# Forcing the run through the general path of a two-layer graph attention kernel

A Trainium2 kernel in raw Bass, reviewed for correctness before it was run.

## The reference

~~~python
import numpy as np
import jax
import jax.numpy as jnp
def _softmax(x, axis=-1):
    return jax.nn.softmax(x, axis=axis)
def _gelu(x):
    return jax.nn.gelu(x, approximate=True)
def _silu(x):
    return jax.nn.silu(x)
def _sigmoid(x):
    return jax.nn.sigmoid(x)
def _layernorm(x, axis=-1, eps=1e-05):
    m = jnp.mean(x, axis=axis, keepdims=True)
    v = jnp.var(x, axis=axis, keepdims=True)
    return (x - m) / jnp.sqrt(v + eps)
def _scatter_add(tgt, idx, src, axis=0):
    return tgt.at[idx].add(src)
def _segment_sum(src, seg, n):
    return jax.ops.segment_sum(src, seg, n)
kernel_name = 'mk_adj_resnorm_d2_adj_r2_a6fed8'
def setup_inputs(seed: int=0):
    np.random.seed(seed)
    _w = jnp.asarray
    def _rec_inputs():
        import jax
        import jax.numpy as jnp
        _gk = jax.random.key(seed)
        x = -0.0005207 + 1.001 * jax.random.normal(jax.random.fold_in(_gk, 1), (4096, 128), jnp.float32)
        _a = jax.random.bernoulli(jax.random.fold_in(_gk, 2), 0.000976562, (4096, 4096))
        _a = jnp.logical_or(_a, jnp.swapaxes(_a, -1, -2))
        _a = jnp.logical_or(_a, jnp.eye(4096, dtype=bool))
        adj = _a.astype(jnp.int32)
        return (x, adj)
    x, adj = _rec_inputs()
    def _L0_gnn_setup():
        import jax, jax.numpy as jnp
        import numpy as np
        N = 4096
        D_IN = 128
        D_HID = 128
        D_OUT = 128
        key = jax.random.key(seed)
        k_x, k_a, k_q, k_k, k_v = jax.random.split(key, 5)
        X = jax.random.normal(k_x, (N, D_IN), dtype=jnp.float32)
        A = jax.random.randint(k_a, (N, N), 0, 2, dtype=jnp.int32)
        A = A * (1 - jnp.eye(N, dtype=jnp.int32))
        Wq = jax.random.normal(k_q, (D_IN, D_HID), dtype=jnp.float32) / 10.0
        Wk = jax.random.normal(k_k, (D_IN, D_HID), dtype=jnp.float32) / 10.0
        Wv = jax.random.normal(k_v, (D_IN, D_OUT), dtype=jnp.float32) / 10.0
        return {'X': X, 'A': A, 'Wq': Wq, 'Wk': Wk, 'Wv': Wv}
    _L0_gnn_all = _L0_gnn_setup()
    _L0_gnn_in = {k: v for k, v in _L0_gnn_all.items() if k in ('Wq', 'Wk', 'Wv')}
    del _L0_gnn_all
    def _L1_gnn_setup():
        import jax, jax.numpy as jnp
        import numpy as np
        N = 4096
        D_IN = 128
        D_OUT = 128
        NEG_INF = -9000000000000000.0
        key = jax.random.key(seed)
        k1, k2, k3, k4 = jax.random.split(key, 4)
        node_features = jax.random.normal(k1, (N, D_IN), dtype=jnp.float32)
        adjacency_matrix = jax.random.randint(k2, (N, N), 0, 2, dtype=jnp.int32)
        W = jax.random.normal(k3, (D_OUT, D_IN), dtype=jnp.float32) / np.sqrt(D_IN)
        b_W = jnp.zeros((D_OUT,), dtype=jnp.float32)
        a_vec = jax.random.normal(k4, (2 * D_OUT,), dtype=jnp.float32) / np.sqrt(2 * D_OUT)
        b_a = jnp.zeros((1,), dtype=jnp.float32)
        return {'node_features': node_features, 'adjacency_matrix': adjacency_matrix, 'W': W, 'b_W': b_W, 'a_vec': a_vec, 'b_a': b_a}
    _L1_gnn_all = _L1_gnn_setup()
    _L1_gnn_in = {k: v for k, v in _L1_gnn_all.items() if k in ('W', 'b_W', 'a_vec', 'b_a')}
    del _L1_gnn_all
    return {'x': x, 'adj': adj, 'L0_gnn_Wq': _L0_gnn_in['Wq'], 'L0_gnn_Wk': _L0_gnn_in['Wk'], 'L0_gnn_Wv': _L0_gnn_in['Wv'], 'L1_gnn_W': _L1_gnn_in['W'], 'L1_gnn_b_W': _L1_gnn_in['b_W'], 'L1_gnn_a_vec': _L1_gnn_in['a_vec'], 'L1_gnn_b_a': _L1_gnn_in['b_a']}
def reference(x, adj, L0_gnn_Wq, L0_gnn_Wk, L0_gnn_Wv, L1_gnn_W, L1_gnn_b_W, L1_gnn_a_vec, L1_gnn_b_a):
    import jax
    import jax.numpy as jnp
    def _L0_gnn_ref(X, A, Wq, Wk, Wv):
        import jax, jax.numpy as jnp
        import numpy as np
        N = 4096
        D_IN = 128
        D_HID = 128
        D_OUT = 128
        n = A.shape[0]
        Af = A.astype(X.dtype) + jnp.eye(n, dtype=X.dtype)
        Q = X @ Wq
        K = X @ Wk
        V = X @ Wv
        S = Q @ K.T
        mask = jnp.nan_to_num(-jnp.inf * (1.0 - Af), nan=0.0)
        P = jax.nn.softmax(S + mask, axis=1)
        return P @ V
    def _L1_gnn_ref(node_features, adjacency_matrix, W, b_W, a_vec, b_a):
        import jax, jax.numpy as jnp
        import numpy as np
        N = 4096
        D_IN = 128
        D_OUT = 128
        NEG_INF = -9000000000000000.0
        h = node_features @ W.T + b_W
        a1, a2 = (a_vec[:D_OUT], a_vec[D_OUT:])
        e = (h @ a1)[:, None] + (h @ a2)[None, :] + b_a[0]
        e = jnp.where(e > 0, e, 0.2 * e)
        scores = jnp.where(adjacency_matrix > 0, e, jnp.float32(NEG_INF))
        attention = jax.nn.softmax(scores, axis=1)
        h_prime = attention @ h
        return h_prime
    x = _layernorm(x + _L0_gnn_ref(x, adj, L0_gnn_Wq, L0_gnn_Wk, L0_gnn_Wv), axis=-1)
    x = _layernorm(x + _L1_gnn_ref(x, adj, L1_gnn_W, L1_gnn_b_W, L1_gnn_a_vec, L1_gnn_b_a), axis=-1)
    return x
_drawn_inputs = setup_inputs
def setup_inputs(seed=0):
    import zlib
    import numpy as np
    out = dict(_drawn_inputs(seed))
    spreads = {'L1_gnn_b_W': (0.0, 0.1)}
    factors = {}
    for name, (base, spread) in spreads.items():
        noise = np.random.default_rng([zlib.crc32(name.encode()), seed]).standard_normal(out[name].shape)
        drawn = base * np.exp(spread * noise) if base else spread * noise
        out[name] = jnp.asarray(drawn.astype(out[name].dtype))
    for name, factor in factors.items():
        out[name] = (out[name] * factor).astype(out[name].dtype)
    return out
~~~

## The kernel before

This version passed the check below.

Parts that the change does not touch are left out, as marked.

~~~python
from contextlib import ExitStack
import numpy as np
import concourse.bass as bass
from concourse import mybir
F32 = mybir.dt.float32
F16 = mybir.dt.float16
I32 = mybir.dt.int32
U32 = mybir.dt.uint32
U16 = mybir.dt.uint16
ALU = mybir.AluOpType
ACT = mybir.ActivationFunctionType
AX = mybir.AxisListType.X
AXY = mybir.AxisListType.XY
P = 128
EPS = 1e-5
SLOPE = 0.2
LIMIT = 60.0
FLT_MAX = float(np.finfo(np.float32).max)
NEG = 9e15
def graph_layers(nc, x, adj, Wq, Wk, Wv, W, b, a_vec, b_a, out, force_general=False):
    N, D = x.shape
    assert D == P and N % 512 == 0
    T = N // P
    Q = 4
    GW = Q * P
    G = N // GW
    PAIRS = T // 2
    CHUNKS = 4
    CW = N // CHUNKS
    PPC = PAIRS // CHUNKS
    NA = 4
    NE = 4
    AHEAD = 2
    assert PAIRS % NA == 0 and PAIRS % NE == 0
    FIN = 7
    FT = 8
    M0_READY, U_READY, W2_READY = 4, 11, 16
    EXT_READY, DIAG_READY, BIASES = 6, 8, 13
    CHECKS_READY = 9
# ... lines 40 to 47 left out
    with ExitStack() as ctx:
        def sb(name, shape, dt=F32):
            return ctx.enter_context(nc.sbuf_tensor(name, shape, dt))
        def sem(name):
            return ctx.enter_context(nc.semaphore(name))
        bank = [ctx.enter_context(nc.psum_tensor(f"bank{i}", [P, 512], F32)) for i in range(8)]
# ... lines 54 to 76 left out
        R = sb("R", [P, GW])
# ... lines 78 to 149 left out
        with nc.Block() as block:
            @block.sync
            def _(sp):
# ... lines 153 to 163 left out
                for c in range(CHUNKS):
                    load(0, c)
                sp.dma_start(diag[:, :], diagonal, allow_slow_non_contiguous=True).then_inc(diag_loaded, 16)
                def store(g):
                    sp.wait_ge(fin_step, FIN * (g + 1))
# ... lines 169 to 206 left out
            def _(act):
# ... lines 208 to 260 left out
                def copy_acc():
                    nc.scalar.copy(acc_t[:, :], ps_acc[:, :]).then_inc(acc_copied, 1)
                group(0, first=True)
                with act.Fori(1, G - 1) as g:
                    group(g)
                group(G - 1, last=True)
                act.wait_ge(mm_done, PAIRS * G)
                copy_acc()
            @block.vector
            def _(dve):
# ... lines 271 to 380 left out
                def group(g, first=False, second=False):
                    for p in range(PAIRS):
# ... lines 383 to 389 left out
                        if not first and p == 13:
                            finish(g - 1, FIN - 1, first=second)
                group(0, first=True)
                group(1, second=True)
                with dve.Fori(2, G) as g:
                    group(g)
# ... lines 396 to 411 left out
                total = float(5 * P)
                if force_general:
                    total += 1.0
                step(nc.vector.tensor_scalar(flag[:, :], ps_misc[0:1, 0:1], total, None, ALU.not_equal), verdict)
            @block.tensor
            def _(pe):
# ... lines 418 to 428 left out
                def layer0(i):
# ... lines 430 to 432 left out
                    for q in range(Q):
                        ins = nc.tensor.matmul(bank[2 + i % 2][:, q * P:(q + 1) * P],
                                               x_tr[:, i % 2, q * P:(q + 1) * P], m0c[:, :], start=True, stop=True)
                    ins.then_inc(y0_ready, 1)
                def xhat_transposed(i):
# ... lines 438 to 441 left out
                def scores(i):
# ... lines 443 to 445 left out
                    for q in range(Q):
                        t = Q * i + q
                        nc.tensor.matmul(ps_misc[:, 3 * D + 2 * t:3 * D + 2 * t + 2],
                                         xhat_t[:, t * P:(t + 1) * P], u[:, :], start=True, stop=True)
                    nc.tensor.matmul(ps_den[:, :], u1_rep[:, :], xhat_t[:, i * GW:(i + 1) * GW],
                                     start=True, stop=True).then_inc(s_ready, 1)
                x_transposed(0)
                nc.tensor.transpose(ps_misc[:, 0:D], w_nat[:, :], ident[:, :])
                nc.tensor.matmul(ps_misc[:, D:D + 2], w_nat[:, :], acol[:, :], start=True,
                                 stop=True).then_inc(pe_const, 1)
                pe.wait_ge(vec_const, M0_READY)
                x_transposed(1)
                layer0(0)
                pe.wait_ge(vec_const, U_READY)
                nc.tensor.matmul(ps_misc[:, D + 2:D + 3], ones[:, :], bb[:, :], start=True, stop=False)
                nc.tensor.matmul(ps_misc[:, D + 2:D + 3], ones[0:1, :], ba[:, :], start=False, stop=True)
                nc.tensor.matmul(ps_misc[:, 2 * D:3 * D], less_last[:, :], w_t[:, :], start=True, stop=False)
                nc.tensor.matmul(ps_misc[:, 2 * D:3 * D], e_last[:, :], brow[:, :], start=False,
                                 stop=True).then_inc(pe_const, 1)
                pe.wait_ge(vec_const, W2_READY)
                for i in range(2, G + 5):
# ... lines 467 to 476 left out
                pe.wait_ge(stat, DIAG_READY)
                nc.tensor.matmul(ps_misc[:, D:D + 4], ones[0:4, :], ext_diag[:, :], start=True,
                                 stop=True).then_inc(stat_pe, 1)
                pe.wait_ge(xhat_ready, G)
                pe.wait_ge(xht_copied, G)
# ... lines 482 to 507 left out
                def project(g, first=False):
# ... lines 509 to 511 left out
                    for q in range(Q):
                        nc.tensor.matmul(ps_den[:, q:q + 1], acc_t[:, q * P:(q + 1) * P], ident[:, P - 1:P],
                                         start=True, stop=True)
                    for q in range(Q):
                        ins = nc.tensor.matmul(ps_out[:, q * P:(q + 1) * P], acc_t[:, q * P:(q + 1) * P], w2c[:, :],
                                               start=True, stop=True)
                    ins.then_inc(fin_mm, 1)
                def group(g, first=False, second=False, last=False):
# ... lines 520 to 528 left out
                for p in range(AHEAD):
                    pair(0, p, early=True)
                group(0, first=True)
                group(1, second=True)
                with pe.Fori(2, G - 1) as g:
                    group(g)
                group(G - 1, last=True)
                project(G - 1)
                pe.wait_ge(verdict, CHECKS_READY)
                nc.tensor.matmul(ps_misc[0:1, 0:1], bad_cols[:, :], ones[:, 0:1], start=True,
                                 stop=True).then_inc(verdict_pe, 1)
        wq = sb("wq", [P, D])
        wk = sb("wk", [P, D])
# ... lines 542 to 568 left out
        g_stored = sem("g_stored")
        KEPT = [4 * G, 7 * G]
        SCORED = [15, 9]
        VARIED = [24, 18]
        ROWS = [25, 19]
        def if_general(eng):
            return eng.If(eng.value_load(flag[0:1, 0:1]) != 0)
        with nc.Block() as block:
            @block.tensor
            def _(pe):
                with if_general(pe):
                    made = [0]
                    def product(ins):
                        made[0] += 1
                        ins.then_inc(g_made, 1)
                        pe.wait_ge(g_kept, made[0])
                    def turned(src):
                        for i in range(G):
                            for q in range(Q):
                                ins = nc.tensor.transpose(bank[0][:, q * P:(q + 1) * P], src[:, Q * i + q, :],
                                                          ident[:, :])
                            product(ins)
                    def by_rows(w):
                        for i in range(G):
                            product(nc.tensor.matmul(bank[0][:, :], w[:, :], xhat_t[:, i * GW:(i + 1) * GW],
                                                     start=True, stop=True))
                    def by_cols(w, bias_row):
                        for i in range(G):
                            for q in range(Q):
                                t = Q * i + q
                                dst = bank[0][:, q * P:(q + 1) * P]
                                ins = nc.tensor.matmul(dst, xhat_t[:, t * P:(t + 1) * P], w[:, :], start=True,
                                                       stop=bias_row is None)
                                if bias_row is not None:
                                    ins = nc.tensor.matmul(dst, ones[0:1, :], bias_row[:, :], start=False, stop=True)
                            product(ins)
                    def tiles(n):
                        with pe.Fori(0, T) as t:
                            if n == 0:
                                pe.wait_ge(g_query[n], t + 1)
                                for c in range(G):
                                    nc.tensor.matmul(bank[c][:, :], q_cur[:, :], k_t[:, c * GW:(c + 1) * GW],
                                                     start=True, stop=True).then_inc(g_prod[n], 1)
                            pe.wait_ge(g_exp[n], t + 1)
                            for c in range(G):
                                for q in range(Q):
                                    j = Q * c + q
                                    ins = nc.tensor.transpose(bank[c][:, q * P:(q + 1) * P],
                                                              scores_row[:, j * P:(j + 1) * P], ident[:, :])
                                ins.then_inc(g_pt[n], 1)
                            pe.wait_ge(g_pt_kept[n], G * (t + 1))
                            for j in range(T):
                                ins = nc.tensor.matmul(bank[0][:, 0:D], p_t[:, j * P:(j + 1) * P], values[:, j, :],
                                                       start=(j == 0), stop=(j == T - 1))
                            ins.then_inc(g_sums[n], 1)
                            pe.wait_ge(g_vec[n], ROWS[n] * (t + 1))
                    pe.wait_ge(g_loaded, 32)
                    turned(x_sb)
                    by_rows(wq)
                    by_rows(wk)
                    by_cols(wv, None)
                    tiles(0)
                    turned(xhat)
                    pe.wait_ge(g_small, 1)
                    by_rows(u2_rep)
                    by_cols(w_t, brow)
                    assert made[0] == KEPT[1]
                    for t in range(T):
                        ins = nc.tensor.matmul(bank[1][:, t:t + 1], xhat_t[:, t * P:(t + 1) * P], u[:, 0:1],
                                               start=True, stop=True)
                    ins.then_inc(g_made, 1)
                    tiles(1)
            @block.scalar
            def _(act):
                with if_general(act):
                    kept = [0]
                    def keep(dst):
                        kept[0] += 1
                        act.wait_ge(g_made, kept[0])
                        nc.scalar.copy(dst, bank[0][:, :]).then_inc(g_kept, 1)
                    def keep_all(dst):
                        for i in range(G):
                            keep(dst(i))
                    def cols(buf):
                        return lambda i: buf[:, i * GW:(i + 1) * GW]
                    def by_tile(buf):
                        return lambda i: buf[:, Q * i:Q * (i + 1), :].rearrange("p q d -> p (q d)")
                    def tiles(n):
                        with act.Fori(0, T) as t:
                            act.dma_start(a_row, adj[bass.ds(t * P, P), :]).then_inc(g_adj[n], 16)
                            act.wait_ge(g_vec[n], ROWS[n] * t + SCORED[n])
                            nc.scalar.activation(scores_row, scores_row, ACT.Exp, bias=neg_max[:, :],
                                                 accum_out=row_sum[:, :]).then_inc(g_exp[n], 1)
                            for c in range(G):
                                act.wait_ge(g_pt[n], G * t + c + 1)
                                nc.scalar.copy(p_t[:, c * GW:(c + 1) * GW], bank[c][:, :]).then_inc(g_pt_kept[n], 1)
                            act.wait_ge(g_vec[n], ROWS[n] * (t + 1))
                            if n == 1:
                                act.dma_start(out_t[:, bass.ds(t, 1), :], out_sb[:, 0:1, :]).then_inc(g_stored, 16)
                                act.wait_ge(g_stored, 16 * (t + 1))
                    keep_all(cols(xhat_t))
                    keep_all(cols(q_t))
                    keep_all(cols(k_t))
                    keep_all(by_tile(values))
                    assert kept[0] == KEPT[0]
                    tiles(0)
                    keep_all(cols(xhat_t))
                    keep_all(cols(k_t))
                    keep_all(by_tile(values))
                    tiles(1)
            @block.sync
            def _(sp):
                with if_general(sp):
                    sp.dma_start(wq[:, :], Wq).then_inc(g_loaded, 16)
                    sp.dma_start(wk[:, :], Wk).then_inc(g_loaded, 16)
                    sp.wait_ge(g_loaded, 32)
            @block.gpsimd
            def _(pool):
                with if_general(pool):
                    for n in range(2):
                        with pool.Fori(0, T) as t:
                            pool.wait_ge(g_vec[n], ROWS[n] * t + VARIED[n])
                            nc.gpsimd.tensor_tensor(frstd[:, 0:1], frv[:, 0:1], minus_half[:, :],
                                                    ALU.pow).then_inc(g_rstd[n], 1)
            @block.vector
            def _(dve):
                with if_general(dve):
                    def tiles(n):
                        dve.wait_ge(g_kept, KEPT[n])
                        with dve.Fori(0, T) as t:
                            done = [0]
                            def step(ins):
                                done[0] += 1
                                ins.then_inc(g_vec[n], 1)
                                dve.wait_ge(g_vec[n], ROWS[n] * t + done[0])
                            if n == 0:
                                step(nc.vector.tensor_copy(q_cur[:, :], q_t[:, bass.ds(t * P, P)]))
                                dve.sem_inc(g_query[n], 1)
                                dve.wait_ge(g_adj[n], 16 * (t + 1))
                                step(nc.vector.tensor_copy(mask, a_row))
                                own = s_all[:, bass.ds(t * P, P)]
                                step(nc.vector.tensor_tensor(own, own, ident[:, :], ALU.add))
                                step(nc.vector.tensor_scalar(mask, mask, -1.0, -1.0, ALU.add, ALU.max))
                                step(nc.vector.tensor_scalar(mask, mask, 1.0, FLT_MAX, ALU.min, ALU.mult))
                                for c in range(G):
                                    dve.wait_ge(g_prod[n], G * t + c + 1)
                                    cc = slice(c * GW, (c + 1) * GW)
                                    step(nc.vector.tensor_tensor(scores_row[:, cc], bank[c][:, :], mask[:, cc],
                                                                 ALU.add))
                            else:
                                step(nc.vector.tensor_copy(s_cur[:, :], s_col[:, bass.ds(t, 1)]))
                                step(nc.vector.tensor_scalar(scores_row, k_t, s_cur[:, :], None, ALU.add))
                                step(nc.vector.scalar_tensor_tensor(out=scores_row, in0=scores_row, scalar=SLOPE,
                                                                    in1=scores_row, op0=ALU.mult, op1=ALU.max))
                                dve.wait_ge(g_adj[n], 16 * (t + 1))
                                step(nc.vector.tensor_scalar(mask, a_row, 0.0, None, ALU.is_gt))
                                step(nc.vector.tensor_tensor(scores_row, scores_row, mask, ALU.mult))
                                step(nc.vector.tensor_scalar(mask, mask, -1.0, NEG, ALU.add, ALU.mult))
                                step(nc.vector.tensor_tensor(scores_row, scores_row, mask, ALU.add))
                            step(nc.vector.reduce_max(neg_max[:, :], scores_row, AX))
                            step(nc.vector.tensor_scalar(neg_max[:, :], neg_max[:, :], -1.0, None, ALU.mult))
                            assert done[0] == SCORED[n]
                            dve.wait_ge(g_sums[n], t + 1)
                            step(nc.vector.reciprocal(rden[:, 0:1], row_sum[:, :]))
                            step(nc.vector.tensor_scalar(yg, bank[0][:, 0:D], rden[:, 0:1], None, ALU.mult))
                            x_in = x_sb if n == 0 else xhat
                            step(nc.vector.tensor_tensor(y[:, 0:1, :], y[:, 0:1, :], x_in[:, bass.ds(t, 1), :],
                                                         ALU.add))
                            step(nc.vector.reduce_sum(mean[:, 0:1], yg, AX))
                            step(nc.vector.tensor_scalar(mean[:, 1:2], mean[:, 0:1], 1.0 / D, None, ALU.mult))
                            step(nc.vector.tensor_scalar(yg, yg, mean[:, 1:2], None, ALU.subtract))
                            step(nc.vector.tensor_tensor(yg2, yg, yg, ALU.mult))
                            step(nc.vector.reduce_sum(fss[:, 0:1], yg2, AX))
                            step(nc.vector.tensor_scalar(frv[:, 0:1], fss[:, 0:1], 1.0 / D, EPS, ALU.mult, ALU.add))
                            assert done[0] == VARIED[n]
                            dve.wait_ge(g_rstd[n], t + 1)
                            dst = xhat[:, bass.ds(t, 1), :] if n == 0 else out_sb[:, 0:1, :]
                            step(nc.vector.tensor_scalar(dst, y[:, 0:1, :], frstd[:, 0:1], None, ALU.mult))
                            assert done[0] == ROWS[n]
                    tiles(0)
                    nc.vector.tensor_scalar(u2_rep[:, :], ones[:, :], u[:, 1:2], None, ALU.mult).then_inc(g_small, 1)
                    dve.wait_ge(g_kept, KEPT[1])
                    dve.wait_ge(g_made, KEPT[1] + 1)
                    nc.vector.tensor_scalar(s_col[:, :], bank[1][:, 0:T], cs[:, :], None,
                                            ALU.add).then_inc(g_small, 1)
                    dve.wait_ge(g_small, 2)
                    tiles(1)
_INS = ['x', 'adj', 'L0_gnn_Wq', 'L0_gnn_Wk', 'L0_gnn_Wv', 'L1_gnn_W', 'L1_gnn_b_W', 'L1_gnn_a_vec', 'L1_gnn_b_a']
def kernel(**inputs):
    import numpy as _np
    import concourse.bacc as _bacc
    from concourse import mybir as _mybir
    from concourse.bass_utils import run_bass_kernel_spmd as _run
    nc = _bacc.Bacc("TRN2", target_bir_lowering=False, num_devices=1)
    arrays, args = {}, []
    for name in _INS:
        a = _np.ascontiguousarray(inputs[name])
        arrays[f"in_{name}_dram"] = a
        args.append(nc.dram_tensor(f"in_{name}_dram", a.shape, _mybir.dt.from_np(a.dtype), kind="ExternalInput").ap())
    out = nc.dram_tensor("out_0_dram", inputs["x"].shape, _mybir.dt.float32, kind="ExternalOutput").ap()
    graph_layers(nc, args[0], args[1], args[2], args[3], args[4], args[5], args[6], args[7], args[8], out)
    r = _run(nc, [arrays], core_ids=[0])
    return r.results[0]["out_0_dram"]
~~~

## The change

The kernel has a fast path that relies on properties of the inputs, and a second block that recomputes both attention layers in full fp32 when the checks raise `flag`. The change passes `force_general=True`, so the expected total becomes 641 instead of 640 and the flag is raised on these inputs. The general path then runs end to end: row-tile softmax attention for both layers, each followed by residual and layer norm. Its result overwrites the fast path's output and should equal the reference.

~~~diff
--- before.py
+++ after.py
@@ -765,7 +765,7 @@
         a = _np.ascontiguousarray(inputs[name])
         arrays[f"in_{name}_dram"] = a
         args.append(nc.dram_tensor(f"in_{name}_dram", a.shape, _mybir.dt.from_np(a.dtype), kind="ExternalInput").ap())
     out = nc.dram_tensor("out_0_dram", inputs["x"].shape, _mybir.dt.float32, kind="ExternalOutput").ap()
-    graph_layers(nc, args[0], args[1], args[2], args[3], args[4], args[5], args[6], args[7], args[8], out)
+    graph_layers(nc, args[0], args[1], args[2], args[3], args[4], args[5], args[6], args[7], args[8], out, force_general=True)
     r = _run(nc, [arrays], core_ids=[0])
     return r.results[0]["out_0_dram"]
~~~

## The check

The check is the build for the chip, then a run in the instruction-level simulator with its race detector on. The run must end, and the outputs must be finite and agree with the reference within bounds. The ways it can end:

A. it passes
B. a data race: two accesses to the same memory (SBUF, PSUM or DRAM) that nothing orders, a PSUM bank conflict among them
C. a semaphore race: a wait that different increments can meet, or an increment or clear that is not ordered with a wait and can change what the wait sees
D. deadlock or hang: instructions wait on each other for ever, whether the build finds the cycle, the simulator stops, or the run times out
E. NaN or inf turns up in an output or on the way
F. wrong values: finite, but they differ from the reference by more than the check allows
G. a read of memory that was never written or still holds another tile's data, or an access out of bounds
H. the build refuses the kernel: no space, an operand or instruction that the hardware rules do not allow, or a check of the builder such as low-precision accumulation
I. the chip stops the program with an error

## The review, before the run

The build barely changes. The second block was already assembled, and only the immediate `total` differs (5·128 + 1). What is new is execution: every engine now enters `with if_general(...)`. N=4096 gives T=32 and G=8.

**Step counts (DVE).**
- Layer 0: q_cur, mask, own and two tensor_scalars make 5. Eight score chunks make 13, max and negate make 15 = `SCORED[0]`, nine more make 24 = `VARIED[0]`, and the last makes 25 = `ROWS[0]`.
- Layer 1: seven, plus two = 9, plus nine = 18, plus one = 19. All match.
- Each `step` waits on its own increment, so same-engine read-after-write is covered.

**Preparation products.** `g_made` and `g_kept` move in lockstep: 4G = 32, then 7G = 56. PE waits for `g_kept` before reusing `bank[0]`. The score columns go to `bank[1]` and raise `g_made` to 57, which DVE awaits as `KEPT[1] + 1`. ACT never needs 57.

**Trip order, layer 0.**
- DVE writes `q_cur` and does `sem_inc(g_query)`; PE writes eight banks (`g_prod`); DVE adds and reduces.
- ACT exponentiates (`g_exp`); PE transposes (`g_pt`); ACT copies `p_t` (`g_pt_kept`).
- PE sums into `bank[0]` (`g_sums`); DVE normalises; Pool does pow (`g_rstd`); DVE finishes.
- PE and ACT end on `g_vec >= ROWS*(t+1)`. No wait cycle exists.

**Reuse while in flight.**
- `a_row` is reloaded only after the trip's last DVE step.
- `scores_row`, `neg_max` and `row_sum` are rewritten after DVE saw `g_sums`, which follows PE's transposes and ACT's exp.
- `out_sb` in trip t+1 is written after `g_sums`. That needs ACT's copies in t+1, which follow `act.wait_ge(g_stored, 16 * (t + 1))`.
- `xhat` is complete before `turned(xhat)`, because PE waited for 800 on `g_vec[0]`.

**Semaphores.** Each general-path counter has one producing engine or queue. `g_adj` and `g_stored` have one DMA in flight. The two loads on `g_loaded` are awaited only at their full 32. `g_small` reaches 2 only after `g_kept` 56, which lies behind PE's wait for 1.

**PSUM.** PE fills bank c+1 while ACT or DVE reads bank c, so banks differ. In `by_cols` with bias, the accumulating matmul directly follows its own start, so the next start clears only bits already finished with. This agrees with the zero-region rule on the Trainium skill's "PSUM — Partial Sum Buffer" page.

**Numerics.**
- Layer 0 mask is clamp(A+I−1, −1, 1)·FLT_MAX, matching `nan_to_num`. Every diagonal entry here is 1, so each row's maximum is FLT_MAX.
- S has a spread of roughly 14, far below half an ulp of FLT_MAX, so the add stays finite.
- Inside Exp, −FLT_MAX−FLT_MAX becomes −inf. The skill page "ScalarE: Activation LUTs" gives exp(−Inf)=0. The diagonal gives exp(0)=1, so the row sum is 1 and no NaN arises.
- Layer 1 uses max(0.2e, e), then `scores*mask + (mask-1)*9e15`, which is the reference's `where`. `cs` should carry b·(a1+a2)+b_a. Values use `w_t` plus `brow`.
- Variance is biased with EPS, and pow −0.5 follows. Everything visible is fp32.

**Uninitialised reads.** All 4096 columns of `mask`, `scores_row` and `p_t` are written before use. `row_sum` comes from `accum_out` in the same trip.

**Least trust.** The join between the blocks lies partly in omitted lines. The fast path's SP stores read `out_sb` and write `out`; ACT now stores the same rows. This is ordered if SP awaits its stores before its block ends. The views behind `a_row`, `mask`, `scores_row`, `q_t`, `k_t` and `values` are also omitted. Ten 16 KiB buffers make 160 KiB per partition, so distinct storage is possible, and `mask` must be `s_all` for `own` to work. `x_sb`, `wv`, `w_t`, `u` and `cs` must also survive the fast path; the visible code writes to none of them before the general path reads them.

Chances: A 75, B 8, C 2, D 3, E 4, F 5, G 2, H 0.5, I 0.5.

Forecast: A

## The result

The version produced NaN or inf.

~~~text
NonfiniteError: dt.float32@a_sb_set+4096:[[16384, 128], [1, 4096]]_scaled_and_biased has 523175 nonfinite elements, 99.78771209716797%
~~~

## The repair

A later version passed the same check. Against the failing version:

~~~diff
--- before.py
+++ after.py
@@ -562,21 +562,21 @@
         g_prod = [sem(f"g_prod{n}") for n in range(2)]
         g_vec = [sem(f"g_vec{n}") for n in range(2)]
         g_exp = [sem(f"g_exp{n}") for n in range(2)]
         g_pt = [sem(f"g_pt{n}") for n in range(2)]
         g_pt_kept = [sem(f"g_pt_kept{n}") for n in range(2)]
         g_sums = [sem(f"g_sums{n}") for n in range(2)]
         g_rstd = [sem(f"g_rstd{n}") for n in range(2)]
         g_stored = sem("g_stored")
         KEPT = [4 * G, 7 * G]
-        SCORED = [15, 9]
-        VARIED = [24, 18]
-        ROWS = [25, 19]
+        SCORED = [16, 10]
+        VARIED = [25, 19]
+        ROWS = [26, 20]
         def if_general(eng):
             return eng.If(eng.value_load(flag[0:1, 0:1]) != 0)
         with nc.Block() as block:
             @block.tensor
             def _(pe):
                 with if_general(pe):
                     made = [0]
                     def product(ins):
                         made[0] += 1
@@ -651,19 +651,19 @@
                             keep(dst(i))
                     def cols(buf):
                         return lambda i: buf[:, i * GW:(i + 1) * GW]
                     def by_tile(buf):
                         return lambda i: buf[:, Q * i:Q * (i + 1), :].rearrange("p q d -> p (q d)")
                     def tiles(n):
                         with act.Fori(0, T) as t:
                             act.dma_start(a_row, adj[bass.ds(t * P, P), :]).then_inc(g_adj[n], 16)
                             act.wait_ge(g_vec[n], ROWS[n] * t + SCORED[n])
-                            nc.scalar.activation(scores_row, scores_row, ACT.Exp, bias=neg_max[:, :],
+                            nc.scalar.activation(scores_row, scores_row, ACT.Exp,
                                                  accum_out=row_sum[:, :]).then_inc(g_exp[n], 1)
                             for c in range(G):
                                 act.wait_ge(g_pt[n], G * t + c + 1)
                                 nc.scalar.copy(p_t[:, c * GW:(c + 1) * GW], bank[c][:, :]).then_inc(g_pt_kept[n], 1)
                             act.wait_ge(g_vec[n], ROWS[n] * (t + 1))
                             if n == 1:
                                 act.dma_start(out_t[:, bass.ds(t, 1), :], out_sb[:, 0:1, :]).then_inc(g_stored, 16)
                                 act.wait_ge(g_stored, 16 * (t + 1))
                     keep_all(cols(xhat_t))
@@ -721,18 +721,20 @@
                                 step(nc.vector.scalar_tensor_tensor(out=scores_row, in0=scores_row, scalar=SLOPE,
                                                                     in1=scores_row, op0=ALU.mult, op1=ALU.max))
                                 dve.wait_ge(g_adj[n], 16 * (t + 1))
                                 step(nc.vector.tensor_scalar(mask, a_row, 0.0, None, ALU.is_gt))
                                 step(nc.vector.tensor_tensor(scores_row, scores_row, mask, ALU.mult))
                                 step(nc.vector.tensor_scalar(mask, mask, -1.0, NEG, ALU.add, ALU.mult))
                                 step(nc.vector.tensor_tensor(scores_row, scores_row, mask, ALU.add))
                             step(nc.vector.reduce_max(neg_max[:, :], scores_row, AX))
                             step(nc.vector.tensor_scalar(neg_max[:, :], neg_max[:, :], -1.0, None, ALU.mult))
+                            step(nc.vector.tensor_scalar(scores_row, scores_row, neg_max[:, :], -FLT_MAX, ALU.add,
+                                                         ALU.max))
                             assert done[0] == SCORED[n]
                             dve.wait_ge(g_sums[n], t + 1)
                             step(nc.vector.reciprocal(rden[:, 0:1], row_sum[:, :]))
                             step(nc.vector.tensor_scalar(yg, bank[0][:, 0:D], rden[:, 0:1], None, ALU.mult))
                             x_in = x_sb if n == 0 else xhat
                             step(nc.vector.tensor_tensor(y[:, 0:1, :], y[:, 0:1, :], x_in[:, bass.ds(t, 1), :],
                                                          ALU.add))
                             step(nc.vector.reduce_sum(mean[:, 0:1], yg, AX))
                             step(nc.vector.tensor_scalar(mean[:, 1:2], mean[:, 0:1], 1.0 / D, None, ALU.mult))
~~~

## Which parts matter

Each of these was run through the same check:

- only the part of the repair at lines 571 to 573 (from `SCORED = [15, 9]`) of the failing version: was refused by the build ("AssertionError:  /   line 769, in kernel: graph_layers(nc, args[0], args[1], args[2], args[3], args[4], args[5], args[6], args[7], args[8], out, force_general=True) /   line 693, in graph_layers: @block.vector")
- only the part of the repair at lines 660 to 660 (from `nc.scalar.activation(scores_row, scores_row, ACT.Exp, bias=neg_max[:, `) of the failing version: produced NaN or inf ("NonfiniteError: dt.float32@a_sb_set+4096:[[16384, 128], [1, 4096]]_acted has 128 nonfinite elements, 0.0244140625%")
- only the part of the repair at lines 730 to 730 (from `assert done[0] == SCORED[n]`) of the failing version: was refused by the build ("AssertionError:  /   line 771, in kernel: graph_layers(nc, args[0], args[1], args[2], args[3], args[4], args[5], args[6], args[7], args[8], out, force_general=True) /   line 693, in graph_layers: @block.vector")
- the repair without its part at lines 571 to 573 (from `SCORED = [15, 9]`) of the failing version: was refused by the build ("AssertionError:  /   line 771, in kernel: graph_layers(nc, args[0], args[1], args[2], args[3], args[4], args[5], args[6], args[7], args[8], out, force_general=True) /   line 693, in graph_layers: @block.vector")
- the repair without its part at lines 660 to 660 (from `nc.scalar.activation(scores_row, scores_row, ACT.Exp, bias=neg_max[:, `) of the failing version: produced NaN or inf, as before
- the repair without its part at lines 730 to 730 (from `assert done[0] == SCORED[n]`) of the failing version: was refused by the build ("AssertionError:  /   line 769, in kernel: graph_layers(nc, args[0], args[1], args[2], args[3], args[4], args[5], args[6], args[7], args[8], out, force_general=True) /   line 693, in graph_layers: @block.vector")

## Why

The change only makes the general path execute. `total` becomes 641, `flag` is raised, and every engine enters its `if_general` block. The fault was already in that block, in layer 0's softmax.

**Arithmetic.** `adj` has ones on its diagonal, and `own` adds the identity, so A+I is 2 on the diagonal, 1 at other neighbours and 0 elsewhere. These two steps turn it into an additive mask:

`step(nc.vector.tensor_scalar(mask, mask, -1.0, -1.0, ALU.add, ALU.max))`
`step(nc.vector.tensor_scalar(mask, mask, 1.0, FLT_MAX, ALU.min, ALU.mult))`

The mask is +FLT_MAX on the diagonal, 0 at other neighbours and −FLT_MAX at non-neighbours. Adding S, of order tens, changes neither extreme, because S is far below an ulp of FLT_MAX. `reduce_max` therefore gives FLT_MAX in every row, and `neg_max` is −FLT_MAX.

The ACT instruction then applies that as its bias:

`nc.scalar.activation(scores_row, scores_row, ACT.Exp, bias=neg_max[:, :],`

- Diagonal: FLT_MAX − FLT_MAX = 0.
- Other neighbours: S − FLT_MAX rounds to −FLT_MAX, which is finite.
- Non-neighbours: −FLT_MAX − FLT_MAX overflows to −inf.

The message names exactly this stage, `_scaled_and_biased`, on a [128, 4096] operand. Of 524288 elements, 523175 are nonfinite, leaving 1113 finite. That is 128 diagonal entries plus 985 neighbours, about 7.7 per row. The generator's symmetrised probability predicts about 8.

Layer 1 cannot produce this, since its mask constant is `NEG`, 9e15. Layer 0 runs first and almost every element of its trip t=0 is a non-neighbour, so the first Exp of `tiles(0)` should already trip the check. The message itself prints no trip number.

**The repair.** Two parts act together. A new DVE step adds `neg_max` and takes the maximum with −FLT_MAX in one `tensor_scalar`, so `scores_row` holds 0 or −FLT_MAX in layer 0. The Exp loses its bias, so it receives finite inputs and adds nothing more.

- Dropping only the bias gave 128 nonfinite elements at `_acted`, 0.0244 % of the tile. That fits one exp(FLT_MAX) per row, on the diagonal.
- Keeping the bias with the rest of the repair still produced NaN or inf. This follows, since −FLT_MAX would receive −FLT_MAX a second time.
- The new step cannot be tested without its counts. One more `step` per trip makes 16/25/26 and 10/19/20, and the asserts on `done[0]` refuse every mismatch. The edits to `SCORED`, `VARIED` and `ROWS` are bookkeeping. They keep the asserts and the waits right, but no arithmetic depends on them.

**Cure or silence.** The softmax weights should not change, because exp(−inf) and exp(−FLT_MAX) are both 0. The repair removes a nonfinite intermediate that the check refuses. The first operation of the fused `tensor_scalar` still overflows for non-neighbours, and the maximum brings the value back before it is written. The passing run shows that the check accepts this.

**Not settled.** No run shows whether the failing version's outputs would have matched the reference had the simulator gone on. Layer 1 gets the clamp through shared code; whether it needs it was not run, though its 9e15 range gives no reason.

## On a chip

On a chip this overflow would probably do no harm. The Trainium skill's "ScalarE: Activation LUTs" says special values are handled after the scale-and-bias step and that −Inf into exp gives 0 (measured), so, taking exp(−FLT_MAX) at the other neighbours as 0 too, the row sum should still be 1. No chip run is shown.

## The review in hindsight

The review found the cause and chose another letter, giving E 4 of 100. Its sentence "Inside Exp, −FLT_MAX−FLT_MAX becomes −inf." is the fault, at the right instruction and with the right operands.

It then closed the suspicion with exp(−Inf)=0 and "the row sum is 1 and no NaN arises". That argues about the value Exp returns. It assumed, without checking, that an infinity is harmless if the function maps it to a finite result. Outcome E covers NaN or inf "in an output or on the way", and the biased operand of `nc.scalar.activation(scores_row, scores_row, ACT.Exp, bias=neg_max[:, :],` is on the way.

The code showed this before any run. The mask is scaled by `FLT_MAX` with both signs, so subtracting the row maximum must overflow at nearly every element, with no clamp between. Having written "becomes −inf", the review should have made E its leading forecast.

Its step counts were right; the repaired constants are each one higher only because a step was added. The named place of least trust, the join between the two blocks, was not where the run failed.

## What to carry to other kernels

When a change switches on a path that did not run before, work its intermediates out on the real inputs, including the operand inside a fused scale-and-bias. A mask of ±FLT_MAX followed by subtracting the row maximum overflows wherever a row holds both signs. The repair that passed subtracts and clamps before the activation and drops the activation's bias; a mask constant with headroom, still far above the scores, is another thing to check, and was not run here. Where the check refuses nonfinite values on the way, an infinity that the function would map to 0 is still a failure. A step added to a counted semaphore sequence needs every dependent count moved with it.
